# A change to a kernel

A Trainium2 kernel in Tile for eight cores. Each change is traced through the code before it is run; then its result is given, and at the end why.

## The inputs

From the reference program:

~~~python
kernel_name = 'mk_xattn_ffn_d1_seqx_r4_ccf8cf'
~~~

The reference program's inputs, by name, type and shape, before any split over the cores:

~~~text
x: bfloat16 [4, 512, 512]
ctx_1024: bfloat16 [4, 512, 256]
L0_xattn_in_proj_w: bfloat16 [512, 256]
L0_xattn_conv_w: bfloat16 [512, 4]
L0_xattn_conv_b: bfloat16 [512]
L0_xattn_x_proj_w: bfloat16 [48, 512]
L0_xattn_dt_proj_w: bfloat16 [512, 16]
L0_xattn_dt_proj_b: bfloat16 [512]
L0_xattn_A_log: bfloat16 [512, 16]
L0_xattn_D: bfloat16 [512]
L0_ffn_w_gate: bfloat16 [2048, 512]
L0_ffn_w_up: bfloat16 [2048, 512]
L0_ffn_w_down: bfloat16 [512, 2048]
~~~

## The kernel

This version passes the check below. Lines that stand in the diff are not repeated here, as marked.

~~~python
import concourse.bass as bass
from concourse import mybir
F32 = mybir.dt.float32
BF = mybir.dt.bfloat16
AF = mybir.ActivationFunctionType
ALU = mybir.AluOpType
PSUM = bass.MemoryType.PSUM
P = 128
L = 512
NS = 16
CH = 128
# ... lines 12 to 18 stand in the diff
    bat = ("core_a", "core_b")
    all8 = ("core_a", "core_b", "hbm")
    return {
        "x": (bat, None, None),
        "ctx_1024": (bat, None, None),
        "L0_xattn_dt_proj_w": ("hbm", None),
        "L0_xattn_dt_proj_b": ("hbm",),
        "L0_xattn_A_log": ("hbm", None),
        "L0_xattn_D": ("hbm",),
        "L0_ffn_w_gate": (all8, None),
        "L0_ffn_w_up": (all8, None),
        "L0_ffn_w_down": (None, all8),
    }
def kernel(tc, ins, outs):
    nc = tc.nc
    V, S, G, T, SP = nc.vector, nc.scalar, nc.gpsimd, nc.tensor, nc.sync
    out = outs[0]
    from contextlib import ExitStack
    with ExitStack() as es:
        sb = es.enter_context(tc.tile_pool(name="sb", bufs=1))
        w1 = es.enter_context(tc.tile_pool(name="w1", bufs=2))
        pp = es.enter_context(tc.tile_pool(name="pp", bufs=2, space=PSUM))
        py = es.enter_context(tc.tile_pool(name="py", bufs=2, space=PSUM))
        pf = es.enter_context(tc.tile_pool(name="pf", bufs=1, space=PSUM))
        es.enter_context(tc.manual_schedule())
        pr_es = ExitStack()
        pr = pr_es.enter_context(tc.tile_pool(name="pr", bufs=1))
        def t(shape, dt, name):
            return sb.tile(shape, dt, name=name)
        def tp(shape, dt, name):
            return pr.tile(shape, dt, name=name)
        def flat(x):
            return x[:].rearrange("p a b -> p (a b)")
        wgT = t([P, 8, 4 * 256], BF, "wgT")
        wuT = t([P, 8, 4 * 256], BF, "wuT")
        wdT = t([P, 8, 2 * 512], BF, "wdT")
# ... lines 55 to 64 stand in the diff
        cw_sb = tp([P, 4, 4], BF, "cw_sb")
        cb_sb = tp([P, 4], BF, "cb_sb")
        xp_sb = tp([P, 512], BF, "xp_sb")
        dtw_sb = tp([P, 2, P], BF, "dtw_sb")
        al_sb = tp([P, 2, NS], BF, "al_sb")
        dtb_sb = tp([P, 2], BF, "dtb_sb")
        D_sb = t([P, 2], BF, "D_sb")
        xz = tp([P, 2, L], BF, "xz")
        xc = t([P, 4, 256], BF, "xc")
        wg_sb = tp([P, 2, 512], BF, "wg_sb")
        wu_sb = tp([P, 2, 512], BF, "wu_sb")
        wd_sb = t([P, 4, 256], BF, "wd_sb")
        ctx_src = ins["ctx_1024"][0].rearrange("(lb p) d -> p lb d", p=P)
        ones = t([P, P], BF, "ones")
        onesd = t([P, P], BF, "onesd")
        ident = t([P, P], BF, "ident")
        V.memset(ones[:], 1.0)
        G.affine_select(
            out=ident[:], in_=ones[:], compare_op=ALU.is_equal, fill=0.0, base=0,
            pattern=[[-1, P]], channel_multiplier=1,
        )
        G.memset(xp_sb[:], 0.0)
        G.memset(dtw_sb[:], 0.0)
        S.preload_act_table_set("exp_and_others")
        SP.dma_start(out=W_sb[:], in_=ins["L0_xattn_in_proj_w"][:, :].rearrange("(et p) d -> p et d", p=P))
        SP.dma_start(out=cw_sb[:], in_=ins["L0_xattn_conv_w"][:, :].rearrange("(et p) k -> p et k", p=P))
        SP.dma_start(out=ctx_sb[:], in_=ctx_src)
        SP.dma_start(out=al_sb[:], in_=ins["L0_xattn_A_log"][:, :].rearrange("(et p) n -> p et n", p=P))
        SP.dma_start(out=wg_sb[:], in_=ins["L0_ffn_w_gate"][:, :].rearrange("(hb p) d -> p hb d", p=P))
        SP.dma_start(out=xp_sb[0:48, :], in_=ins["L0_xattn_x_proj_w"][:, :])
        SP.dma_start(out=cb_sb[:], in_=ins["L0_xattn_conv_b"][:].rearrange("(et p) -> p et", p=P))
        SP.dma_start(out=dtw_sb[:, :, 0:16], in_=ins["L0_xattn_dt_proj_w"][:, :].rearrange("(et p) r -> p et r", p=P))
        SP.dma_start(out=dtb_sb[:], in_=ins["L0_xattn_dt_proj_b"][:].rearrange("(et p) -> p et", p=P))
        hs = SP.snap(SP.partition_id() % 2)
        SP.dma_start(
            out=xz[:], in_=ins["x"][0][bass.ds(hs * 256, 256), :].rearrange("(et p) l -> p et l", p=P)
        )
        hv = V.snap(V.partition_id() % 2)
        SP.dma_start(out=wu_sb[:], in_=ins["L0_ffn_w_up"][:, :].rearrange("(hb p) d -> p hb d", p=P))
        SP.dma_start(out=wd_sb[:], in_=ins["L0_ffn_w_down"][:, :].rearrange("(db p) h -> p db h", p=P))
        SP.dma_start(out=D_sb[:], in_=ins["L0_xattn_D"][:].rearrange("(et p) -> p et", p=P))
# ... lines 106 to 112 stand in the diff
            inc = cc.remote_dma_broadcast_einops(dst, src, remote_sem=sem, **kw)
            cc.wait_inc(sem, inc, acquire=[dst])
        V.memset(onesd[:], 1.0 / 512.0)
        epst = t([P, 1], F32, "epst")
        V.memset(epst[:], EPS)
        nonesd = t([P, P], BF, "nonesd")
        V.memset(nonesd[:], -1.0 / 512.0)
        xin = tp([P, 4, 3 + L], BF, "xin")
        V.memset(xin[:, :, 0:3], 0.0)
        NAB = 4
        abuf = [t([P, HN, SEG], F32, f"abuf{i}") for i in range(NAB)]
        bbuf = [t([P, HN, SEG], BF, f"bbuf{i}") for i in range(NAB)]
# ... lines 125 to 130 stand in the diff
        slots = [(pp, "pro"), (pp, "pro"), (py, "y"), (py, "y"), (pf, "g"), (pf, "g"), (pf, "u"), (pf, "o")]
        def bank(shape, dt):
            pool, tag = slots[nb[0] % 8]
            nb[0] += 1
            return pool.tile(shape, dt, name="bk_" + tag, tag=tag, bufs=2 if tag == "g" else None)
        def transposes(blocks, ncols=1024):
            ps = bank([P, ncols], BF)
            for i, blk in enumerate(blocks):
                T.transpose(ps[:, i * P:(i + 1) * P], blk, ident[:])
            return ps
        ctxT = tp([P, 2, L], BF, "ctxT")
        WT = tp([P, 2, 512], BF, "WT")
        diagw = tp([P, 4, 4, P], BF, "diagw")
        xpT = tp([P, 4, P], BF, "xpT")
        dtT = tp([P, 256], BF, "dtT")
        u = t([P, 4, L], BF, "u")
        xdbl = t([P, L], BF, "xdbl")
        delta = t([P, 2, L], F32, "delta")
        du = t([P, 2, L], BF, "du")
        uown = t([P, 2, L], BF, "uown")
        Bbc = t([P, NCH, NS, CH], BF, "Bbc")
        Cbc = t([P, NCH, NS, CH], BF, "Cbc")
        bc_dram = nc.dram_tensor("bc_dram", [NCH, 32, CH], BF)
        HL = 256
        wps = bank([P, P], F32)
        for i in range(26):
            T.matmul(wps[:], ones[:], ones[:], start=True, stop=True)
        for e2 in range(2):
            ps = transposes([W_sb[:, et, db * P:(db + 1) * P] for db in range(2) for et in (2 * e2, 2 * e2 + 1)], 512)
            dst, src = WT[:, :, e2 * 256:e2 * 256 + 256], ps[:].rearrange("p (a b) -> p a b", a=2)
            if e2 == 0:
                S.copy(dst, src)
            else:
                V.tensor_copy(dst, src)
        for lh in range(2):
            ps = transposes([ctx_sb[:, lb, db * P:(db + 1) * P] for db in range(2) for lb in range(2 * lh, 2 * lh + 2)], 512)
            dst, src = ctxT[:, :, lh * 256:lh * 256 + 256], ps[:].rearrange("p (a b) -> p a b", a=2)
            if lh == 1:
                S.copy(dst, src)
            else:
                V.tensor_copy(dst, src)
        def taps(eng, et):
            for k in range(4):
                eng.tensor_scalar(diagw[:, et, k, :], ident[:], cw_sb[:, et, k:k + 1], None, ALU.mult)
        taps(V, 0)
        taps(V, 1)
        taps(G, 3)
        aexp = t([P, 2, NS], F32, "aexp")
        Aneg = t([P, 2, NS], F32, "Aneg")
        S.activation(aexp[:], al_sb[:], AF.Exp)
        G.tensor_scalar(Aneg[:], aexp[:], -1.0, None, ALU.mult)
        def inproj(l0):
            for e2 in range(2):
                ps = bank([P, 2, HL], F32)
                for e in range(2):
                    et = 2 * e2 + e
                    for db in range(2):
                        T.matmul(ps[:, e, :], WT[:, db, et * P:(et + 1) * P], ctxT[:, db, l0:l0 + HL], start=db == 0, stop=db == 1)
                dst = xin[:, 2 * e2:2 * e2 + 2, 3 + l0:3 + l0 + HL]
                if e2 == 0:
                    S.copy(dst, ps[:])
                else:
                    V.tensor_copy(dst, ps[:])
        cb_f = t([P, 4], F32, "cb_f")
        def conv(l0, e2):
            ps = bank([P, 2, HL], F32)
            for e in range(2):
                et = 2 * e2 + e
                for k in range(4):
                    T.matmul(ps[:, e, :], diagw[:, et, k, :], xin[:, et, l0 + k:l0 + k + HL], start=k == 0, stop=k == 3)
            for e in range(2):
                et = 2 * e2 + e
                S.activation(u[:, et, l0:l0 + HL], ps[:, e, :], AF.Silu, bias=cb_f[:, et:et + 1])
        inproj(0)
        taps(V, 2)
        inproj(256)
        S.preload_act_table_set("silu_and_others")
        V.tensor_copy(cb_f[:], cb_sb[:])
# ... lines 209 to 218 stand in the diff
            V.bn_stats(st[:, et, :], xz[:, et, :])
        for et in range(2):
            V.bn_aggr(mv[:, et, :], st[:, et, :])
        ve = t([P, 2], F32, "ve")
# ... lines 223 to 228 stand in the diff
        V.tensor_copy(dtb_f[:], dtb_sb[:])
        conv(0, 0)
        conv(0, 1)
        conv(256, 0)
        def xproj(l0):
            ps = bank([P, HL], F32)
            for et in range(4):
                T.matmul(ps[:], xpT[:, et, :], u[:, et, l0:l0 + HL], start=et == 0, stop=et == 3)
            V.tensor_copy(xdbl[:, l0:l0 + HL], ps[:])
        def bounce(src, c0):
            SP.dma_start(
                out=bc_dram[c0:c0 + 2, :, :].rearrange("c n l -> n c l"), in_=src.rearrange("n (c l) -> n c l", c=2),
            )
        def dtproj(l0):
            ps = bank([P, 2, HL], F32)
            for et in range(2):
                T.matmul(ps[:, et, :], dtT[:, et * P:(et + 1) * P], xdbl[:, l0:l0 + HL], start=True, stop=True)
            return ps
        def softplus(ps, l0):
            for et in range(2):
                S.activation(delta[:, et, l0:l0 + HL], ps[:, et, :], AF.Softplus, bias=dtb_f[:, et:et + 1])
        def own(l0):
            V.tensor_copy(uown[:, :, l0:l0 + HL], u[:, bass.ds(hv * 2, 2), l0:l0 + HL])
        def mkdu(l0):
            V.tensor_tensor(du[:, :, l0:l0 + HL], delta[:, :, l0:l0 + HL], uown[:, :, l0:l0 + HL], ALU.mult)
        def load_bc(c, which):
            if which == 0:
                SP.dma_start(out=Bbc[:, c, :, :], in_=bc_dram[c, 0:16, :].partition_broadcast(P))
            else:
                SP.dma_start(out=Cbc[:, c, :, :], in_=bc_dram[c, 16:32, :].partition_broadcast(P))
        for et in range(2):
            V.tensor_scalar(zt[:, et, :], xz[:, et, :], mv[:, et, 0:1], rstd[:, et:et + 1], ALU.subtract, ALU.mult)
        xproj(0)
        bounce(xdbl[16:48, 0:256], 0)
        load_bc(0, 0)
        load_bc(0, 1)
        load_bc(1, 0)
        load_bc(1, 1)
        S.activation(flat(sz), flat(zt), AF.Silu)
        conv(256, 1)
        S.preload_act_table_set("softplus")
        pe0 = dtproj(0)
        xproj(256)
        pe1 = dtproj(256)
        softplus(pe0, 0)
        softplus(pe1, 256)
        S.preload_act_table_set("exp_and_others")
# ... lines 276 to 303 stand in the diff
        xT = t([P, 2, L], BF, "xT")
        xd2 = t([P, 2, CH], BF, "xd2")
        diagD = t([P, 2, P], BF, "diagD")
# ... lines 307 to 317 stand in the diff
            load_bc(c, 0)
# ... lines 319 to 563 stand in the diff
~~~

## The check

Each version is built for the chip and then run in the instruction-level simulator with its race detector on. The run must end, and the outputs must be finite and agree with the reference within bounds. A version can fail by a data race, a semaphore race, a deadlock, NaN or inf, wrong values, a read of memory that it has not written, or a refusal by the build. The simulator fills memory that was never written with NaN and refuses most reads of bytes that still belong to an earlier tile. Tile gives a tile its slot at its first write; tiles of one tag take their slots in the order in which the code first writes them, while other ready work may be reordered; a deadlock over slots is found when the kernel is built.

## Change 1, to the kernel above

~~~diff
--- before.py
+++ after.py
@@ -12,7 +12,16 @@
 NCH = L // CH
 SEG = CH + 2
 HN = 8
-TOK = 64
+CHUNKS = [(0, 128), (128, 128), (256, 128), (384, 64), (448, 64)]
+NK = len(CHUNKS)
+LAST = NK - 1
+SCHED = [
+    "5B:xcp 6A:sq 6M:var 6B:rs 7A:xn 7M:g0 7B:u0 8A:act0 8M:sg0 8B:g1 9A:gt0 9A:u1 9M:act1 9B:sg1 9B:d0 10A:gt1 10M:d1 10B:x3 11A:out",
+    "9M:xcp 9B:sq 10A:var 10M:rs 10B:xn 10B:g0 11M:u0 11B:act0 12A:sg0 12A:g1 12M:gt0 12M:u1 12B:act1 13A:sg1 13A:d0 13A:gt1 13M:d1 13B:x3 14A:out",
+    "13M:xcp 13B:sq 13B:var 14A:rs 14M:xn 14M:g0 14B:u0 14B:act0 15A:sg0 15A:g1 15A:gt0 15M:u1 15M:act1 15B:sg1 15B:d0 15B:gt1 15B:d1 T2:x3 T3:out",
+    "15B:xcp T1:sq T2:var T2:rs T3:xn T4:g0 T5:u0 T6:act0 T7:sg0 T8:gt0 T9:d0 T10:x3 T11:out",
+    "T30:xn T30:out",
+]
 EPS = 1e-5
 GROUPS = [list(range(8))]
 def input_shard_spec():
@@ -55,10 +64,11 @@
         wgs = t([P, 4, 256], BF, "wgs")
         wus = t([P, 4, 256], BF, "wus")
         wds = t([P, 2, 512], BF, "wds")
-        xsend = [t([P, 8, 32], BF, f"xsend{c}") for c in range(NCH)]
-        xrecv = [t([P, 8, 32], BF, f"xrecv{c}") for c in range(NCH)]
-        osend = [t([P, 256], BF, f"osend{c}") for c in range(NCH - 1)] + [t([TOK, 512], BF, "osend_l")]
-        orecv = [t([P, 8, 256], BF, f"orecv{c}") for c in range(NCH - 1)] + [t([TOK, 8, 512], BF, "orecv_l")]
+        xsend = [t([P, 8, ln // 4], BF, f"xsend{c}") for c, (_, ln) in enumerate(CHUNKS)]
+        xrecv = [t([P, 8, ln // 4], BF, f"xrecv{c}") for c, (_, ln) in enumerate(CHUNKS)]
+        oshape = [[P, 256] if ln == CH else [32, 512] for _, ln in CHUNKS]
+        osend = [t(sh, BF, f"osend{c}") for c, sh in enumerate(oshape)]
+        orecv = [t([sh[0], 8, sh[1]], BF, f"orecv{c}") for c, sh in enumerate(oshape)]
         shared = [wgT[:], wuT[:], wdT[:]] + [a[:] for a in xrecv] + [a[:] for a in orecv]
         ctx_sb = tp([P, 4, 256], BF, "ctx_sb")
         W_sb = tp([P, 4, 256], BF, "W_sb")
@@ -106,7 +116,7 @@
         SP.dma_start(
             out=xc[:], in_=ins["x"][0][:, bass.ds(hs * 256, 256)].rearrange("(lb p) e -> p lb e", p=P)
         )
-        nsem = 3 + 2 * NCH
+        nsem = 3 + 2 * NK
         cc = es.enter_context(tc.collective(replica_groups=GROUPS, shared_outs=shared, sems=nsem))
         sems = list(cc.sems)
         def bcast(dst, src, sem, **kw):
@@ -125,6 +135,13 @@
         for i in range(NAB):
             G.memset(abuf[i][:, :, 0:2], 0.0)
             G.memset(bbuf[i][:, :, 0:2], 0.0)
+        def late_memsets():
+            for i in range(2):
+                G.memset(aL[i][:, :, :, 0:2], 0.0)
+                for j in range(2):
+                    G.memset(bL[i][j][:, :, 0:2], 0.0)
+        aL = [t([P, 2, NS, 66], F32, f"aL{i}") for i in range(2)]
+        bL = [[t([P, NS, 66], BF, f"bL{i}{j}") for j in range(2)] for i in range(2)]
         mhalf = t([P, 2], F32, "mhalf")
         G.memset(mhalf[:], -0.5)
         nb = [0]
@@ -209,10 +226,6 @@
         ps = transposes([wg_sb[:, hb, db * P:(db + 1) * P] for db in range(4) for hb in range(2)])
         V.tensor_copy(flat(wgs), ps[:])
         bcast(wgT[:], flat(wgs), sems[0], repeat="R p f -> S p R f")
-        ps = transposes([xp_sb[:, et * P:(et + 1) * P] for et in range(4)], 512)
-        V.tensor_copy(flat(xpT), ps[:])
-        ps = transposes([dtw_sb[:, et, :] for et in range(2)], 256)
-        V.tensor_copy(dtT[:], ps[:])
         st = t([P, 2, 6], F32, "st")
         mv = t([P, 2, 2], F32, "mv")
         for et in range(2):
@@ -223,6 +236,10 @@
         rstd = t([P, 2], F32, "rstd")
         V.tensor_scalar(ve[:], mv[:, :, 1], EPS, None, ALU.add)
         G.tensor_tensor(rstd[:], ve[:], mhalf[:, 0:2], ALU.pow)
+        ps = transposes([xp_sb[:, et * P:(et + 1) * P] for et in range(4)], 512)
+        V.tensor_copy(flat(xpT), ps[:])
+        ps = transposes([dtw_sb[:, et, :] for et in range(2)], 256)
+        V.tensor_copy(dtT[:], ps[:])
         zt = tp([P, 2, L], BF, "zt")
         sz = t([P, 2, L], BF, "sz")
         dtb_f = t([P, 2], F32, "dtb_f")
@@ -276,28 +293,35 @@
         own(0)
         own(256)
         mkdu(0)
-        def exps(g):
-            c, et, hf = g // 4, (g % 4) // 2, g % 2
-            a = abuf[g % NAB]
-            for n in range(HN):
-                S.activation(
-                    a[:, n, 2:], delta[:, et, c * CH:(c + 1) * CH], AF.Exp, scale=Aneg[:, et, hf * HN + n:hf * HN + n + 1]
-                )
+        slots_ = [(c, et, hf * HN, HN) for c in range(NCH - 1) for et in range(2) for hf in range(2)]
+        slots_ += [(c, et, 0, NS) for c in (NK - 2, NK - 1) for et in range(2)]
+        def abv(g):
+            c, et, n0, nn = slots_[g]
+            if nn == HN:
+                return abuf[g % NAB][:], bbuf[g % NAB][:]
+            return aL[et][:, c - (NK - 2), :, :], bL[et][c - (NK - 2)][:]
+        def exps(j, lo=0, hi=HN):
+            c, et, hf = j // 4, (j % 4) // 2, j % 2
+            for n in range(lo, hi):
+                nn = hf * HN + n
+                src = delta[:, et, c * CH:(c + 1) * CH]
+                if c < NCH - 1:
+                    dst = abuf[j % NAB][:, n, 2:]
+                else:
+                    dst, src = aL[et][:, :, nn, 2:], src.rearrange("p (a b) -> p a b", a=2)
+                S.activation(dst, src, AF.Exp, scale=Aneg[:, et, nn:nn + 1])
+        def bcv(buf, g):
+            c, et, n0, nn = slots_[g]
+            l0, ln = CHUNKS[c]
+            return buf[:, l0 // CH, n0:n0 + nn, l0 % CH:l0 % CH + ln]
         def bmul(g):
-            c, et, hf = g // 4, (g % 4) // 2, g % 2
-            b = bbuf[g % NAB]
-            dus = du[:, et, c * CH:(c + 1) * CH]
+            c, et, n0, nn = slots_[g]
+            l0, ln = CHUNKS[c]
             V.tensor_tensor(
-                b[:, :, 2:], dus.unsqueeze(1).to_broadcast([P, HN, CH]), Bbc[:, c, hf * HN:(hf + 1) * HN, :], ALU.mult,
+                abv(g)[1][:, :, 2:], du[:, et, l0:l0 + ln].unsqueeze(1).to_broadcast([P, nn, ln]), bcv(Bbc, g), ALU.mult,
             )
         exps(0)
         exps(1)
-        ps = transposes([wu_sb[:, hb, db * P:(db + 1) * P] for db in range(4) for hb in range(2)])
-        V.tensor_copy(flat(wus), ps[:])
-        ps = transposes([wd_sb[:, db, hb * P:(hb + 1) * P] for hb in range(2) for db in range(4)])
-        V.tensor_copy(flat(wds), ps[:])
-        bcast(wuT[:], flat(wus), sems[1], repeat="R p f -> S p R f")
-        bcast(wdT[:], flat(wds), sems[2], repeat="R p f -> S p R f")
         mkdu(256)
         bmul(0)
         bmul(1)
@@ -307,11 +331,20 @@
         wgv = wgT[:].rearrange("p r (d h) -> p r d h", d=4)
         wuv = wuT[:].rearrange("p r (d h) -> p r d h", d=4)
         wdv = wdT[:].rearrange("p r (h d) -> p r h d", h=2)
-        def rest():
+        def weight_u():
+            ps = transposes([wu_sb[:, hb, db * P:(db + 1) * P] for db in range(4) for hb in range(2)])
+            S.copy(flat(wus), ps[:])
+            bcast(wuT[:], flat(wus), sems[1], repeat="R p f -> S p R f")
+        def weight_d():
+            ps = transposes([wd_sb[:, db, hb * P:(hb + 1) * P] for hb in range(2) for db in range(4)])
+            S.copy(flat(wds), ps[:])
+            bcast(wdT[:], flat(wds), sems[2], repeat="R p f -> S p R f")
+        def mk_diagD():
+            for et in range(2):
+                V.tensor_scalar(diagD[:, et, :], ident[:], D_sb[:, et:et + 1], None, ALU.mult)
+        def mk_xT():
             ps = transposes([xc[:, lb, et * P:(et + 1) * P] for et in range(2) for lb in range(4)])
             V.tensor_copy(flat(xT), ps[:])
-            for et in range(2):
-                V.tensor_scalar(diagD[:, et, :], ident[:], D_sb[:, et:et + 1], None, ALU.mult)
         def late_bc(c):
             G.tensor_copy(xd2[:, c % 2, :], xdbl[:, c * CH:(c + 1) * CH])
             SP.dma_start(out=bc_dram[c, :, :], in_=xd2[16:48, c % 2, :])
@@ -319,245 +352,291 @@
             load_bc(c, 1)
         pr_es.close()
         wk = es.enter_context(tc.tile_pool(name="wk", bufs=2, reuse_waits="tile"))
-        def centred(r):
+        def centred(c):
+            r = xrecv[c]
+            tk = CHUNKS[c][1] // 8
             def rt(i):
                 return r[:].rearrange("p (b i) t -> p b i t", i=2).rearrange("p b h (e t) -> p b (h e) t", e=2)[:, :, i, :]
-            xcp = pp.tile([P, 4, 4, 16], F32, name="xcp", tag="pro")
+            xcp = pp.tile([P, 4, 4, tk], F32, name="xcp", tag="pro")
             T.matmul(xcp[:], ident[:], flat(r), start=True, stop=False)
             for j in range(4):
-                T.matmul(xcp[:], nonesd[:], rt(j).unsqueeze(2).to_broadcast([P, 4, 4, 16]), start=False, stop=j == 3)
+                T.matmul(xcp[:], nonesd[:], rt(j).unsqueeze(2).to_broadcast([P, 4, 4, tk]), start=False, stop=j == 3)
             return xcp
         def flat3(x):
             return x[:].rearrange("p a b c -> p (a b c)")
-        def squares(xcp):
-            sq = wk.tile([P, 4, TOK], BF, name="sq", tag="sq")
+        def squares(xcp, tk):
+            sq = wk.tile([P, 4, 4 * tk], BF, name="sq", tag="sq")
             S.activation(sq[:].rearrange("p d (b t) -> p b d t", b=4), xcp[:], AF.Square)
-            xcn = wk.tile([P, 4, 4, 16], BF, name="xcn", tag="xcn")
+            xcn = wk.tile([P, 4, 4, tk], BF, name="xcn", tag="xcn")
             S.copy(flat3(xcn), flat3(xcp))
             return sq, xcn
+        def scaled(xcn, rb, tk):
+            xn = wk.tile([P, 4, 4, tk], BF, name="xn", tag="xn")
+            V.tensor_tensor(xn[:], xcn[:], rb.rearrange("p (b t) -> p b t", b=4).unsqueeze(2).to_broadcast([P, 4, 4, tk]), ALU.mult)
+            return xn
         def proj(ps, wv, xn, blocks):
             for i, H in enumerate(blocks):
                 for d in range(4):
                     T.matmul(ps[:, i, :], wv[:, H // 2, d, (H % 2) * P:(H % 2 + 1) * P], xn[:, :, d, :], start=d == 0, stop=d == 3)
-        def down(o, gt, blocks, first, last):
+        def down(o, gt, tok, blocks, last):
             for i, H in enumerate(blocks):
                 for d in range(4):
                     T.matmul(
-                        o[:, :, d, :], wdv[:, H // 2, H % 2, d * P:(d + 1) * P], gt[:, i * TOK:(i + 1) * TOK],
+                        o[:, :, d, :], wdv[:, H // 2, H % 2, d * P:(d + 1) * P], gt[:, i * tok:(i + 1) * tok],
                         start=False, stop=last and d == 3 and i == len(blocks) - 1,
                     )
-        def residual(o, r):
-            T.matmul(o[:], ident[:], flat(r), start=True, stop=False)
-        def gbuf():
-            return pf.tile([P, 8, TOK], F32, name="g", tag="g", bufs=2)
+        def residual(o, c):
+            T.matmul(o[:], ident[:], flat(xrecv[c]), start=True, stop=False)
+        def gather(c):
+            bcast(orecv[c][:], osend[c][:], sems[3 + NK + c], repeat="R p f -> S p R f")
+        def store(c, engs):
+            l0, ln = CHUNKS[c]
+            tk = ln // 8
+            nq = ln // 64
+            i = 0
+            for k in range(nq):
+                for b in range(4):
+                    engs[i % len(engs)].dma_start(
+                        out=out[b, l0:l0 + ln, :].rearrange("(R t) (k d) -> t R k d", t=tk, k=nq)[:, :, k, :],
+                        in_=orecv[c][k * 4 * tk + b * tk:k * 4 * tk + b * tk + tk, :, :],
+                    )
+                    i += 1
         def ffn(c):
-            xcp = centred(xrecv[c])
-            yield
-            sq, xcn = squares(xcp)
-            yield
-            var = pp.tile([P, TOK], F32, name="var", tag="pro")
-            for i in range(4):
-                T.matmul(var[0:TOK, 0:1], sq[:, i, :], onesd[:, 0:1], start=i == 0, stop=i == 3)
-            yield
-            vee = wk.tile([TOK, 1], F32, name="vee", tag="vee")
-            V.tensor_scalar(vee[:], var[0:TOK, 0:1], EPS, None, ALU.add)
-            rs = wk.tile([TOK, 1], F32, name="rs", tag="rs")
-            G.tensor_tensor(rs[:], vee[:], mhalf[0:TOK, 0:1], ALU.pow)
-            dg = wk.tile([TOK, TOK], BF, name="dg", tag="dg")
-            G.tensor_scalar(dg[:], ident[0:TOK, 0:TOK], rs[:, 0:1], None, ALU.mult)
-            yield
-            rb = pp.tile([P, TOK], F32, name="rb", tag="pro")
-            T.matmul(rb[:], ones[0:TOK, :], dg[:], start=True, stop=True)
-            xn = wk.tile([P, 4, 4, 16], BF, name="xn", tag="xn")
-            V.tensor_tensor(xn[:], xcn[:], rb[:].rearrange("p (b t) -> p b t", b=4).unsqueeze(2).to_broadcast([P, 4, 4, 16]), ALU.mult)
-            g0 = gbuf()
-            proj(g0, wgv, xn, range(8))
-            u0 = pf.tile([P, 8, TOK], F32, name="up", tag="u")
-            proj(u0, wuv, xn, range(8))
-            yield
-            g1 = gbuf()
-            proj(g1, wgv, xn, range(8, 16))
-            yield
+            tk = CHUNKS[c][1] // 8
+            tok = 4 * tk
+            npass = tok // 32
+            nblk = 16 // npass
+            late = c >= NK - 3
             def act(g, up):
-                th = wk.tile([P, 8 * TOK], BF, name="fth", tag="fth")
+                th = wk.tile([P, 512], BF, name="fth", tag="fth")
                 S.activation(th[:], flat(g), AF.Tanh, scale=0.5)
-                uc = wk.tile([P, 8 * TOK], BF, name="uc", tag="uc")
+                uc = wk.tile([P, 512], BF, name="uc", tag="uc")
                 S.activation(uc[:], flat(up), AF.Copy, scale=0.5)
                 return th, uc
             def silu(th, g):
-                sg = wk.tile([P, 8 * TOK], BF, name="sg", tag="sg")
+                sg = wk.tile([P, 512], BF, name="sg", tag="sg")
                 V.scalar_tensor_tensor(sg[:], th[:], 1.0, flat(g), ALU.add, ALU.mult)
                 return sg
             def mul(sg, uc):
-                gt = wk.tile([P, 8 * TOK], BF, name="gated", tag="gated")
-                G.tensor_tensor(gt[:], sg[:], uc[:], ALU.mult)
+                gt = wk.tile([P, 512], BF, name="gated", tag="gated")
+                (V if late else G).tensor_tensor(gt[:], sg[:], uc[:], ALU.mult)
                 return gt
+            def gate_proj(q):
+                g = pf.tile([P, nblk, tok], F32, name="g", tag="g", bufs=2)
+                proj(g, wgv, xn, range(q * nblk, q * nblk + nblk))
+                return g
+            def up_proj(q):
+                up = pf.tile([P, nblk, tok], F32, name="up", tag="u")
+                proj(up, wuv, xn, range(q * nblk, q * nblk + nblk))
+                return up
+            xcp = centred(c)
+            yield "xcp"
+            sq, xcn = squares(xcp, tk)
+            yield "sq"
+            var = pp.tile([P, tok], F32, name="var", tag="pro")
+            for i in range(4):
+                T.matmul(var[0:tok, 0:1], sq[:, i, :], onesd[:, 0:1], start=i == 0, stop=i == 3)
+            yield "var"
+            vee = wk.tile([tok, 1], F32, name="vee", tag="vee")
+            V.tensor_scalar(vee[:], var[0:tok, 0:1], EPS, None, ALU.add)
+            rs = wk.tile([tok, 1], F32, name="rs", tag="rs")
+            G.tensor_tensor(rs[:], vee[:], mhalf[0:tok, 0:1], ALU.pow)
+            dg = wk.tile([tok, tok], BF, name="dg", tag="dg")
+            G.tensor_scalar(dg[:], ident[0:tok, 0:tok], rs[:, 0:1], None, ALU.mult)
+            yield "rs"
+            rb = pp.tile([P, tok], F32, name="rb", tag="pro")
+            T.matmul(rb[:], ones[0:tok, :], dg[:], start=True, stop=True)
+            xn = scaled(xcn, rb[:], tk)
+            yield "xn"
+            g0 = gate_proj(0)
+            yield "g0"
+            u0 = up_proj(0)
+            yield "u0"
             th0, uc0 = act(g0, u0)
-            yield
+            yield "act0"
             sg0 = silu(th0, g0)
-            u1 = pf.tile([P, 8, TOK], F32, name="up", tag="u")
-            proj(u1, wuv, xn, range(8, 16))
-            yield
+            yield "sg0"
+            if npass == 2:
+                g1 = gate_proj(1)
+                yield "g1"
             gt0 = mul(sg0, uc0)
-            th1, uc1 = act(g1, u1)
-            yield
-            sg1 = silu(th1, g1)
-            o = pf.tile([P, 4, 4, 16], F32, name="o", tag="o")
-            residual(o, xrecv[c])
-            down(o, gt0, range(8), True, False)
-            yield
-            gt1 = mul(sg1, uc1)
-            yield
-            down(o, gt1, range(8, 16), False, True)
-            yield
-            x3 = wk.tile([P, 4, TOK], BF, name="x3", tag="x3")
-            for h in range(2):
-                S.copy(
-                    x3[:, h::2, :].rearrange("p e (b t) -> p e b t", b=4), o[:, :, 2 * h:2 * h + 2, :].rearrange("p b e t -> p e b t"),
-                )
-            tr = pp.tile([P, 256], BF, name="tr", tag="pro")
-            for q in range(2):
-                T.transpose(tr[:, q * P:(q + 1) * P], x3[:, 2 * q:2 * q + 2, :].rearrange("p a k -> p (a k)"), ident[:])
-            yield
-            S.copy(osend[c][:], tr[:])
-            bcast(orecv[c][:], osend[c][:], sems[3 + NCH + c], repeat="R p f -> S p R f")
-            for k in range(2):
-                for b in range(4):
-                    SP.dma_start(
-                        out=out[b, c * CH:(c + 1) * CH, :].rearrange("(R t) (k d) -> t R k d", t=16, k=2)[:, :, k, :],
-                        in_=orecv[c][k * 64 + b * 16:k * 64 + b * 16 + 16, :, :],
+            yield "gt0"
+            if npass == 2:
+                u1 = up_proj(1)
+                yield "u1"
+                th1, uc1 = act(g1, u1)
+                yield "act1"
+                sg1 = silu(th1, g1)
+                yield "sg1"
+            o = pf.tile([P, 4, 4, tk], F32, name="o", tag="o")
+            residual(o, c)
+            down(o, gt0, tok, range(nblk), npass == 1)
+            yield "d0"
+            if npass == 2:
+                gt1 = mul(sg1, uc1)
+                yield "gt1"
+                down(o, gt1, tok, range(8, 16), True)
+                yield "d1"
+            x3 = wk.tile([P, 4, tok], BF, name="x3", tag="x3")
+            tr = pp.tile([P, 512], BF, name="tr", tag="pro")
+            if npass == 2:
+                for h in range(2):
+                    S.copy(
+                        x3[:, h::2, :].rearrange("p e (b t) -> p e b t", b=4), o[:, :, 2 * h:2 * h + 2, :].rearrange("p b e t -> p e b t"),
                     )
-            yield
-        STAGES = ["5B", "6A", "6B", "7A", "7B", "8B", "9A", "9B", "10A", "10B", "11A", "11B", "12B", "13A"]
+                for q in range(2):
+                    T.transpose(tr[:, q * P:(q + 1) * P], x3[:, 2 * q:2 * q + 2, :].rearrange("p a k -> p (a k)"), ident[:])
+                yield "x3"
+                S.copy(osend[c][:], tr[:, 0:256])
+            else:
+                S.copy(x3[:].rearrange("p d (b t) -> p d b t", b=4), o[:].rearrange("p b d t -> p d b t"))
+                for d in range(4):
+                    T.transpose(tr[0:tok, d * P:(d + 1) * P], x3[:, d, :], ident[:])
+                yield "x3"
+                S.copy(osend[c][:], tr[0:tok, :])
+            gather(c)
+            store(c, [SP])
+            yield "out"
         def ffn_last(c):
+            tk = CHUNKS[c][1] // 8
+            tok = 4 * tk
             S.preload_act_table_set("natural_log_exp_and_others")
-            xcp = centred(xrecv[c])
-            yield
-            sq, xcn = squares(xcp)
-            var = pp.tile([P, TOK], F32, name="var", tag="pro")
+            xcp = centred(c)
+            sq, xcn = squares(xcp, tk)
+            var = pp.tile([P, tok], F32, name="var", tag="pro")
             for i in range(4):
                 T.matmul(var[:], onesd[:], sq[:, i, :], start=i == 0, stop=i == 3)
-            lv = wk.tile([P, TOK], F32, name="lv", tag="lv", bufs=1)
+            lv = wk.tile([P, tok], F32, name="lv", tag="lv", bufs=1)
             S.activation(lv[:], var[:], AF.Ln, bias=epst[:, 0:1])
-            rs = wk.tile([P, TOK], F32, name="rsl", tag="rsl", bufs=1)
+            rs = wk.tile([P, tok], F32, name="rsl", tag="rsl", bufs=1)
             S.activation(rs[:], lv[:], AF.Exp, scale=-0.5)
             S.preload_act_table_set("silu_and_others")
-            xn = wk.tile([P, 4, 4, 16], BF, name="xn", tag="xn")
-            V.tensor_tensor(xn[:], xcn[:], rs[:].rearrange("p (b t) -> p b t", b=4).unsqueeze(2).to_broadcast([P, 4, 4, 16]), ALU.mult)
-            yield
-            o = pf.tile([P, 4, 4, 16], F32, name="o", tag="o")
-            residual(o, xrecv[c])
+            xn = scaled(xcn, rs[:], tk)
+            yield "xn"
+            o = py.tile([P, 4, 4, tk], F32, name="ol", tag="y")
+            residual(o, c)
             gts = []
-            for q in range(4):
-                blocks = range(4 * q, 4 * q + 4)
-                g = pf.tile([P, 4, TOK], F32, name="g", tag="g", bufs=2) if q % 2 == 0 else py.tile([P, 4, TOK], F32, name="gy", tag="y")
+            for q in range(2):
+                blocks = range(8 * q, 8 * q + 8)
+                g = pf.tile([P, 8, tok], F32, name="g", tag="g", bufs=2)
                 proj(g, wgv, xn, blocks)
-                up = pf.tile([P, 4, TOK], F32, name="up", tag="u") if q % 2 == 0 else py.tile([P, 4, TOK], F32, name="uy", tag="y")
+                up = py.tile([P, 8, tok], F32, name="uy", tag="y") if q == 0 else pf.tile([P, 8, tok], F32, name="up", tag="u")
                 proj(up, wuv, xn, blocks)
-                sg = wk.tile([P, 4 * TOK], BF, name="sgl", tag="sgl")
+                sg = wk.tile([P, 8 * tok], BF, name="sgl", tag="sgl")
                 S.activation(sg[:], flat(g), AF.Silu)
-                gt = wk.tile([P, 4 * TOK], BF, name="gtl", tag="gtl", bufs=4)
+                gt = wk.tile([P, 8 * tok], BF, name="gtl", tag="gtl")
                 V.tensor_tensor(gt[:], sg[:], flat(up), ALU.mult)
                 gts.append(gt)
-                if q >= 1:
-                    down(o, gts[q - 1], range(4 * q - 4, 4 * q), q == 1, False)
-            down(o, gts[3], range(12, 16), False, True)
-            x3 = wk.tile([P, 4, TOK], BF, name="x3", tag="x3")
+            for q in range(2):
+                down(o, gts[q], tok, range(8 * q, 8 * q + 8), q == 1)
+            x3 = wk.tile([P, 4, tok], BF, name="x3", tag="x3")
             xv = x3[:].rearrange("p d (b t) -> p d b t", b=4)
             ov = o[:].rearrange("p b d t -> p d b t")
             S.copy(xv[:, 0:2], ov[:, 0:2])
             V.tensor_copy(xv[:, 2:4], ov[:, 2:4])
             tr = pp.tile([P, 512], BF, name="tr", tag="pro")
             for d in range(4):
-                T.transpose(tr[0:TOK, d * P:(d + 1) * P], x3[:, d, :], ident[:])
-            S.copy(osend[c][:, 0:256], tr[0:TOK, 0:256])
-            V.tensor_copy(osend[c][:, 256:512], tr[0:TOK, 256:512])
-            bcast(orecv[c][:], osend[c][:], sems[3 + NCH + c], repeat="R p f -> S p R f")
-            for b in range(4):
-                eng = S if b % 2 else SP
-                eng.dma_start(
-                    out=out[b, c * CH:(c + 1) * CH, :].rearrange("(R t) d -> t R d", t=16),
-                    in_=orecv[c][b * 16:b * 16 + 16, :, :],
-                )
-            yield
-        NB = NCH * 4
-        plan = {"0A": [iter([rest()])], "1A": [], "4B": [], "6B": []}
+                T.transpose(tr[0:tok, d * P:(d + 1) * P], x3[:, d, :], ident[:])
+            S.copy(osend[c][:, 0:256], tr[0:tok, 0:256])
+            V.tensor_copy(osend[c][:, 256:512], tr[0:tok, 256:512])
+            gather(c)
+            store(c, [SP, S])
+            yield "out"
+        NB = len(slots_)
         plan = {}
         def at(stage, fn):
             plan.setdefault(stage, []).append(fn)
-        at("0B", rest)
+        def step(c, name):
+            got = next(ffns[c])
+            assert got == name, (c, got, name)
+        at("0B", late_memsets)
+        at("0B", mk_diagD)
+        at("1B", weight_u)
+        at("2M", mk_xT)
+        at("2B", weight_d)
         at("1A", lambda: late_bc(2))
         at("6A", lambda: late_bc(3))
-        ffns = [ffn(c) for c in range(NCH - 1)]
-        for c in range(NCH - 1):
-            for stage in STAGES:
-                at(f"{int(stage[:-1]) + 4 * c}{stage[-1]}", lambda c=c: next(ffns[c]))
+        ffns = [ffn(c) for c in range(NK - 1)] + [ffn_last(NK - 1)]
+        for c, sched in enumerate(SCHED):
+            for item in sched.split():
+                stage, name = item.split(":")
+                at(stage, lambda c=c, name=name: step(c, name))
         def run(stage):
             for fn in plan.pop(stage, []):
                 fn()
         hcs = {}
         ys = {}
         def scan(g):
-            c, et, hf = g // 4, (g % 4) // 2, g % 2
-            a, b = abuf[g % NAB], bbuf[g % NAB]
-            h = wk.tile([P, HN, SEG], BF, name="h", tag="h", bufs=4)
+            c, et, n0, nn = slots_[g]
+            ln = CHUNKS[c][1]
+            a, b = abv(g)
+            h = wk.tile([P, nn, ln + 2], BF, name="h", tag="h", bufs=4)
             V.tensor_tensor_scan(
-                h[:].rearrange("p n s -> p (n s)"), a[:].rearrange("p n s -> p (n s)"),
-                b[:].rearrange("p n s -> p (n s)"), 0.0, ALU.mult, ALU.add,
+                h[:].rearrange("p n s -> p (n s)"), a.rearrange("p n s -> p (n s)"),
+                b.rearrange("p n s -> p (n s)"), 0.0, ALU.mult, ALU.add,
             )
-            hc = wk.tile([P, HN, CH], BF, name="hc", tag="hc", bufs=3)
-            eng = V if g == NB - 1 else G
-            eng.tensor_tensor(hc[:], h[:, :, 2:], Cbc[:, c, hf * HN:(hf + 1) * HN, :], ALU.mult)
+            hc = wk.tile([P, nn, ln], BF, name="hc", tag="hc", bufs=3)
+            cs = bcv(Cbc, g)
+            split = 0 if g == NB - 1 else nn // 2 if g in (3, 7, 11, 13) else nn
+            if split:
+                G.tensor_tensor(hc[:, 0:split, :], h[:, 0:split, 2:], cs[:, 0:split, :], ALU.mult)
+            if split == 0:
+                V.tensor_tensor(hc[:, 0:nn // 2, :], h[:, 0:nn // 2, 2:], cs[:, 0:nn // 2, :], ALU.mult)
+                split = nn // 2
+            if split < nn:
+                V.tensor_tensor(hc[:, split:, :], h[:, split:, 2:], cs[:, split:, :], ALU.mult)
             hcs[g] = hc
-            if c < NCH - 1:
-                G.tensor_copy(b[:, :, 1], h[:, :, SEG - 1])
+            if g < 8:
+                G.tensor_copy(bbuf[g % NAB][:, :, 1], h[:, :, ln + 1])
+            elif g < 12:
+                G.tensor_copy(bL[et][0][:, n0:n0 + nn, 1], h[:, :, ln + 1])
+            elif g < 14:
+                G.tensor_copy(bL[et][1][:, :, 1], h[:, :, ln + 1])
         def accum(g):
-            c, et, hf = g // 4, (g % 4) // 2, g % 2
-            l0, l1 = c * CH, (c + 1) * CH
-            if hf == 0:
-                ys[g // 2] = py.tile([P, CH], F32, name="y", tag="y")
-            y = ys[g // 2]
-            if hf == 0:
-                T.matmul(y[:], diagD[:, et, :], uown[:, et, l0:l1], start=True, stop=False)
+            c, et, n0, nn = slots_[g]
+            l0, ln = CHUNKS[c]
+            if n0 == 0:
+                ys[c, et] = py.tile([P, ln], F32, name="y", tag="y")
+            y = ys[c, et]
+            if n0 == 0:
+                T.matmul(y[:], diagD[:, et, :], uown[:, et, l0:l0 + ln], start=True, stop=False)
             hc = hcs.pop(g)
-            for n in range(HN):
-                T.matmul(y[:], ident[:], hc[:, n, :], start=False, stop=(hf == 1 and n == HN - 1))
-        def gate(g):
-            c, et, hf = g // 4, (g % 4) // 2, g % 2
-            l0, l1 = c * CH, (c + 1) * CH
-            y = ys.pop(g // 2)
-            gt = wk.tile([P, CH], BF, name="gt", tag="gt")
-            V.tensor_tensor(gt[:], y[:], sz[:, et, l0:l1], ALU.mult)
+            for n in range(nn):
+                T.matmul(y[:], ident[:], hc[:, n, :], start=False, stop=n0 + n == NS - 1)
+        def gate(c, et):
+            l0, ln = CHUNKS[c]
+            y = ys.pop((c, et))
+            gt = wk.tile([P, ln], BF, name="gt", tag="gt")
+            V.tensor_tensor(gt[:], y[:], sz[:, et, l0:l0 + ln], ALU.mult)
             V.tensor_tensor(
                 xsend[c][:].rearrange("p s (e t) -> p s e t", e=2)[:, :, et, :],
                 gt[:].rearrange("p (s t) -> p s t", s=8),
-                xT[:, et, l0:l1].rearrange("p (s t) -> p s t", s=8), ALU.add,
+                xT[:, et, l0:l0 + ln].rearrange("p (s t) -> p s t", s=8), ALU.add,
             )
             if et == 1:
                 bcast(xrecv[c][:], xsend[c][:], sems[3 + c], rearrange="R p S f -> S p R f")
+        gates = {3: [(0, 0)], 4: [(0, 1)], 7: [(1, 0)], 8: [(1, 1)], 11: [(2, 0)], 12: [(2, 1)], 14: [(3, 0), (3, 1)], 15: [(4, 0)]}
+        exps(2)
         for g in range(NB):
             run(f"{g}A")
-            if g + 2 < NB:
-                exps(g + 2)
+            if g + 3 < NB:
+                exps(g + 3, 0, 4)
             scan(g)
+            run(f"{g}M")
             if g >= 1:
                 accum(g - 1)
-                if g % 2 == 0:
-                    gate(g - 1)
+            for c, et in gates.get(g, []):
+                gate(c, et)
+            if g + 3 < NB:
+                exps(g + 3, 4, 8)
             run(f"{g}B")
             if g + 2 < NB:
                 bmul(g + 2)
         accum(NB - 1)
-        gate(NB - 1)
-        f3 = ffn_last(NCH - 1)
-        for stage in ("16A", "16B", "17A", "17B", "18A"):
-            run(stage)
-        next(f3)
-        run("18B")
-        run("19A")
-        next(f3)
-        for stage in ("19B", "20B", "21A"):
-            run(stage)
-        for _ in f3:
-            pass
+        gate(LAST, 1)
+        for i in range(40):
+            run(f"T{i}")
+        for f in ffns:
+            for _ in f:
+                raise AssertionError("a step is missing from SCHED")
         assert not plan, plan
~~~

### Trace

1. Hunks in order.
   - Constants: `TOK` goes; `CHUNKS` (128,128,128,64,64), `NK=5`, `LAST=4` and `SCHED` arrive.
   - Exchange tiles: five each of xsend, xrecv, osend and orecv; the last two osend are [32,512].
   - `nsem = 3 + 2 * NK` = 13.
   - New `aL` and `bL`, with `late_memsets`.
   - The xpT/dtT transposes move behind rstd.
   - `slots_` (16 entries), `abv`, `exps(j, lo, hi)`, `bcv`, `bmul`. The wu/wd transposes leave this place.
   - `weight_u`, `weight_d`, `mk_diagD`, `mk_xT` are staged functions.
   - `centred`, `squares`, `down`, `ffn`, `store` and `ffn_last` take the chunk's width.
   - The main loop gains M stages, split products, a `gates` table and T stages.

2. `slots_`: g=0..11 are (c, et, half) for c=0..2; g=12..15 are (3,0), (3,1), (4,0), (4,1) with 16 states. Is the decay ready in time? scan(12) reads `aL[0][:, 0]`, all 16 states, from exps(12) and exps(13), traced at g=9 and g=10. scan(13) needs exps(14) and exps(15), traced at g=11 and g=12. exps(2) precedes the loop. At g=0, exps(3) writes abuf[3]; at g=1, exps(4) writes abuf[0], whose reader scan(0) is already traced. Ready in every case.

3. The carry. g<8 writes column 1 of bbuf[g%4], read by g+4. g=8..11 write `bL[et][0][:, n0:n0 + nn, 1]`; g=12,13 write `bL[et][1]` from h index 65, the last of 66. Columns 0:2 of `aL` and `bL` are zeroed at 0B, before the carries into `bL`. `bcv` for l0=448 gives Bbc index 3, columns 64:128. late_bc(3) at 6A comes first. This is sound.

4. Step names. Two-pass order is xcp sq var rs xn g0 u0 act0 sg0 g1 gt0 u1 act1 sg1 d0 gt1 d1 x3 out, and the first three SCHED lines spell it. The fourth omits g1, u1, act1, sg1, gt1 and d1, which agrees with npass=1. The fifth is xn, out. All stages run, so both asserts hold.

5. PSUM: 2 pro, 2 y, 2 g, 1 u and 1 o make eight banks. In 13B the order is x3 of chunk 1, then sq and var of chunk 2: tr takes rb's slot, and var takes xcp's, already read by sq. T2/T3 go likewise: tr of chunk 2 is copied out before rb of chunk 3. For y, accum(12) and accum(13) hold both slots until gates 14 frees them; `ol` and `uy` follow gate(4,1). gate_proj(1) needs g0's partner slot only. No slot cycle appears.

6. Narrow chunks: tk=8, tok=32; in `ffn` nblk=16, so g is [P,16,32], 512 fp32, exactly one bank. tr[0:32, d*128:] receives [32,128] and osend is [32,512]. `store` has nq=1 and reads orecv rows b*8 to b*8+7. Semaphore indices reach 3+5+4=12 of 13. These shapes close. Within o, only `residual` starts the bank.

7. The moved reads: who owns their bytes? `weight_d` reads wd_sb, made by `t(...)` in sb; `mk_xT` reads xc, also sb. `weight_u` reads wu_sb, but the unchanged line is `wu_sb = tp([P, 2, 512], BF, "wu_sb")`, in pool pr. `pr_es.close()` is traced before the loop, and `weight_u` runs at 1B. Previously its transposes stood before the close. This read now follows the end of its pool.

8. Could the bytes survive? wk is opened straight after the close, in the space pr gave back. By stage 1B, scan(0) and scan(1) have made h and hc tiles there. In creation order wu_sb lies at about 9888 to 11936 in pr; h takes 4×2112=8448, so hc's first slot would span 8448 to 10496, over it. The exact placement is not printed. Even if the close waited for wu_sb's reader, hc(0) would wait on `weight_u`'s transposes, which stand on the tensor queue behind accum(0), a reader of hc(0). Neither reading is healthy.

9. Space, since growth is large. Bytes per partition in sb:
   - wgT, wuT, wdT 49152; wgs, wus, wds 6144.
   - xsend and xrecv 4096.
   - osend 3×512+2×1024=3584; orecv 3×4096+2×8192=28672. Subtotal 91648.
   - D_sb 32, xc and wd_sb 4096, ones, onesd, ident 768, epst 32, nonesd 256: 96832.
   - abuf 4×4160=16640, bbuf 4×2080=8320: 121792.
   - aL 2×8448=16896, bL 4×2112=8448, mhalf 32: 147168.
   - u 4096, xdbl 1024, delta 4096, du and uown 4096, Bbc and Cbc 32768: 193248.
   - aexp, Aneg 256; cb_f, st, mv, ve, rstd, dtb_f 224; sz 2048; xT 2048; xd2 512; diagD 512: 198848.

10. pr beside it: ctx_sb and W_sb 4096, cw/cb/al/dtb 160, xp_sb 1024, dtw_sb 512, xz 2048, wg_sb and wu_sb 4096, xin 4128, ctxT and WT 4096, diagw 4096, xpT 1024, dtT 512, zt 2048: 27840. Together 226688. The Trainium skill's SBUF page gives 224 KiB active less 16 KiB descriptor scratch, about 208 KiB or 212992 bytes. The sum is 13696 over.

11. With wk instead of pr: h 8448, hc 6144, sq, xcn, xn, x3 4096, fth, uc, sg, gated 8192, sgl and gtl 2048, gt 512, dg 256, vee, rs 128, lv, rsl 256: 30080. Total 228928, also above 212992, though 448 below the raw 229376. The old version had 34560 less in sb, so it fitted easily. Only a builder that gave up the scratch region would accept this.

12. Weighing. The schedule, carries, banks and narrow shapes hold. Two faults remain: the allocation exceeds usable SBUF by over 13 KiB, met at the build on every schedule, and wu_sb is read after its pool closed. The space refusal ranks first. The forecast is a refused build, with the stale wu_sb read next should the space be granted.

Verdict before the run: the build refuses it (chance of passing: 10 in 100).

### Result

The version was refused by the build.

~~~text
ValueError: Not enough space for pool "pr" with 27.1875 kb per partition, max_allocated=0 in MemoryType.SB. There was 13.65625 kb per partition left
Pool allocated at kernel.py:64
~~~

## Trying a fix

Steps 9 to 11 found the space fault. Pool pr's 27.1875 kb is step 10's 27840 bytes. The 13.65625 kb left, 13984 bytes, puts the ceiling 160 below step 10's 212992 on that step's count. Growth of sb, chiefly aL and bL, set it off; step 7's stale wu_sb needs mending too.

~~~diff
--- before.py
+++ after.py
@@ -83,5 +83,5 @@
         xc = t([P, 4, 256], BF, "xc")
         wg_sb = tp([P, 2, 512], BF, "wg_sb")
-        wu_sb = tp([P, 2, 512], BF, "wu_sb")
+        wu_sb = t([P, 2, 512], BF, "wu_sb")
         wd_sb = t([P, 4, 256], BF, "wd_sb")
         ctx_src = ins["ctx_1024"][0].rearrange("(lb p) d -> p lb d", p=P)
@@ -141,6 +141,4 @@
                 for j in range(2):
                     G.memset(bL[i][j][:, :, 0:2], 0.0)
-        aL = [t([P, 2, NS, 66], F32, f"aL{i}") for i in range(2)]
-        bL = [[t([P, NS, 66], BF, f"bL{i}{j}") for j in range(2)] for i in range(2)]
         mhalf = t([P, 2], F32, "mhalf")
         G.memset(mhalf[:], -0.5)
@@ -161,11 +159,11 @@
         xpT = tp([P, 4, P], BF, "xpT")
         dtT = tp([P, 256], BF, "dtT")
-        u = t([P, 4, L], BF, "u")
+        u = tp([P, 4, L], BF, "u")
         xdbl = t([P, L], BF, "xdbl")
         delta = t([P, 2, L], F32, "delta")
         du = t([P, 2, L], BF, "du")
         uown = t([P, 2, L], BF, "uown")
-        Bbc = t([P, NCH, NS, CH], BF, "Bbc")
-        Cbc = t([P, NCH, NS, CH], BF, "Cbc")
+        Bbc = t([P, 3, NS, CH], BF, "Bbc")
+        Cbc = t([P, 3, NS, CH], BF, "Cbc")
         bc_dram = nc.dram_tensor("bc_dram", [NCH, 32, CH], BF)
         HL = 256
@@ -271,7 +269,7 @@
         def load_bc(c, which):
             if which == 0:
-                SP.dma_start(out=Bbc[:, c, :, :], in_=bc_dram[c, 0:16, :].partition_broadcast(P))
+                SP.dma_start(out=Bbc[:, c % 3, :, :], in_=bc_dram[c, 0:16, :].partition_broadcast(P))
             else:
-                SP.dma_start(out=Cbc[:, c, :, :], in_=bc_dram[c, 16:32, :].partition_broadcast(P))
+                SP.dma_start(out=Cbc[:, c % 3, :, :], in_=bc_dram[c, 16:32, :].partition_broadcast(P))
         for et in range(2):
             V.tensor_scalar(zt[:, et, :], xz[:, et, :], mv[:, et, 0:1], rstd[:, et:et + 1], ALU.subtract, ALU.mult)
@@ -314,5 +312,5 @@
             c, et, n0, nn = slots_[g]
             l0, ln = CHUNKS[c]
-            return buf[:, l0 // CH, n0:n0 + nn, l0 % CH:l0 % CH + ln]
+            return buf[:, (l0 // CH) % 3, n0:n0 + nn, l0 % CH:l0 % CH + ln]
         def bmul(g):
             c, et, n0, nn = slots_[g]
@@ -353,4 +351,6 @@
         pr_es.close()
         wk = es.enter_context(tc.tile_pool(name="wk", bufs=2, reuse_waits="tile"))
+        aL = [wk.tile([P, 2, NS, 66], F32, name=f"aL{i}", tag=f"aL{i}", bufs=1) for i in range(2)]
+        bL = [[wk.tile([P, NS, 66], BF, name=f"bL{i}", tag=f"bL{i}", bufs=1)] * 2 for i in range(2)]
         def centred(c):
             r = xrecv[c]
@@ -523,7 +523,7 @@
                 up = py.tile([P, 8, tok], F32, name="uy", tag="y") if q == 0 else pf.tile([P, 8, tok], F32, name="up", tag="u")
                 proj(up, wuv, xn, blocks)
-                sg = wk.tile([P, 8 * tok], BF, name="sgl", tag="sgl")
+                sg = wk.tile([P, 8 * tok], BF, name="sgl", tag="sg")
                 S.activation(sg[:], flat(g), AF.Silu)
-                gt = wk.tile([P, 8 * tok], BF, name="gtl", tag="gtl")
+                gt = wk.tile([P, 8 * tok], BF, name="gtl", tag="gated")
                 V.tensor_tensor(gt[:], sg[:], flat(up), ALU.mult)
                 gts.append(gt)
~~~

By step 9's count sb falls to 163264 bytes; with pr's 29888 that is 193152, and with wk's 49152 it is 212416, only 416 below the measured ceiling of 212832. Chunk 3 reuses chunk 0's Bbc and Cbc rows after bmul(3) and scan(3); bL is rewritten after scan(12) and scan(13). u is last read before the close. The narrow margin and faults hidden behind the refusal, in placement or scheduling, are the main risks. Chance of passing: 72 in 100.

The patched version passed the check.

The pass bears out the space cause: both "pr" and the later "wk" now fit. It was not run on a chip. The patch cures the fault and keeps `SCHED`. Chunk 3's loads wait for chunk 0's readers, and both late `bL` uses share one buffer. No run tested the `wu_sb` hunk alone; calling `weight_u()` before `pr_es.close()` would mend that read too, but without its delay to 1B.

## Why change 1 failed

The rule is that all pools open together must fit one partition. The build enforces it, and the Trainium skill's SBUF page gives about 208 KiB usable. Before the change "sb" held 34560 bytes less, which left 48544 for "pr". After the close a later pool may lie on a tile's bytes; before the change `wu_sb`'s transposes stood before `pr_es.close()`, ahead of everything in `wk`.

On a chip. The build refuses this version, so no program exists and nothing reaches a chip.

The trace in hindsight. The forecast of a refused build was right, and steps 9 and 10 decided it. Step 10's "13696 over" misses the true shortfall: 27840 - 13984 = 13856, or 160 more. The printed tiles do add up to 198848, so nothing printed places those 160 bytes. The result settles step 11's doubt about a builder that gives up the scratch region: it refused "pr" already. Step 8 rested on a guessed placement inside "wk" and was not run. The second fault, of step 7, was never shown by a run; in the patched version `wu_sb` is made by `t(...)`, so the read no longer follows the end of its pool.

To carry over. When a change adds or enlarges SBUF tiles, sum every pool open at the same time per partition against the roughly 208 KiB usable. When a use moves past a pool's close, check which pool owns each tile it reads.
